# A change to a kernel

A Trainium2 kernel in Tile. Each change is traced through the code before it is run; then its result is given, and at the end why.

## The inputs

From the reference program:

~~~python
kernel_name = 'mk_perceiver_d1_seqx_r2_46bd22'
~~~

The reference program's inputs, by name, type and shape:

~~~text
x: float32 [16, 64, 2048]
ctx_4096: float32 [16, 1601, 2048]
L0_xattn_conv_w: float32 [1, 2, 7]
L0_xattn_bn_gamma: float32 [1]
L0_xattn_bn_beta: float32 [1]
L0_attn_wq: float32 [2048, 2048]
L0_attn_wk: float32 [2048, 512]
L0_attn_wv: float32 [2048, 512]
L0_attn_wo: float32 [2048, 2048]
L0_ffn_gate_w: float32 [8, 2048]
L0_ffn_base_w: float32 [2048, 2048]
L0_ffn_base_b: float32 [2048]
L0_ffn_lora_A: float32 [8, 16, 2048]
L0_ffn_lora_B: float32 [8, 2048, 16]
~~~

## The kernel

This version passes the check below. Parts that the changes do not touch are left out, as marked.

~~~python
from contextlib import ExitStack
import numpy as np
import concourse.bass as bass
import concourse.tile as tile
from concourse import mybir
from concourse._compat import with_exitstack
F32 = mybir.dt.float32
F32R = mybir.dt.float32r
U8 = mybir.dt.uint8
F8 = mybir.dt.float8e4
AF = mybir.ActivationFunctionType
ALU = mybir.AluOpType
AX = mybir.AxisListType
P = 128
B, S, D = 16, 64, 2048
T = B * S
NC = D // P
CTX = 1601
K_TOP = 38
# ... lines 20 to 22 left out
E, R = 8, 16
HALF = T // 2
HB = B // 2
CK = 4
REST = CTX - S
CUT = 53
G = 4
SIGNED = 1, 2, 2, 2
# ... lines 31 to 44 stand in the diff
GONE = float(np.finfo(np.float32).min)
PAD = -3.0e38
C_ID, C_COS, C_SIN, C_MASK, C_ONE, C_SHIFT = 0, 128, 192, 256, 320, 321
N_SHIFT = 390
N_CONST = C_SHIFT + N_SHIFT
def constants():
    c = np.zeros((P, N_CONST), np.float32)
    c[:, C_ID:C_ID + P] = np.eye(P, dtype=np.float32)
    freqs = np.float32(1.0) / np.float32(10000.0) ** (
        np.arange(0, HD, 2, dtype=np.float32) / np.float32(HD))
    ang = np.outer(np.arange(S, dtype=np.float32), freqs.astype(np.float32)).astype(np.float32)
    c[:, C_COS:C_COS + S] = np.tile(np.cos(ang).T, (4, 1))
    sin = np.sin(ang).T
    c[:, C_SIN:C_SIN + S] = np.concatenate([-sin, sin, -sin, sin])
    q = np.arange(P)[:, None] % S
    c[:, C_MASK:C_MASK + S] = np.where(np.arange(S)[None, :] > q, np.float32(-1e30), np.float32(0))
    c[:, C_ONE] = 1.0
# ... lines 62 to 85 stand in the diff
    psj = ctx.enter_context(tc.tile_pool(name="psj", bufs=4, space=PSUM))
    psa = ctx.enter_context(tc.tile_pool(name="psa", bufs=4, space=PSUM))
    dram = ctx.enter_context(tc.tile_pool(name="dram", bufs=1, space=bass.MemoryType.DRAM))
    def bank(name):
        return psa.tile([P, 512], F32, tag="psa", name=name)
    def jbank(name):
        return psj.tile([P, 512], F32, tag="psj", name=name)
    mean_w = const.tile([P, P], F32, name="mean_w")
# ... lines 94 to 98 left out
    csb = const.tile([P, C_SHIFT], F32, name="csb")
    nc.scalar.dma_start(out=csb, in_=cst[:, :C_SHIFT])
    ident = csb[:, C_ID:C_ID + P]
# ... lines 102 to 107 left out
    mean0 = const.tile([P, T], F32, name="mean0")
    mean1 = const.tile([P, HALF], F32, name="mean1")
    rstds = const.tile([P, 2, HALF], F32, name="rstds")
    rs = const.tile([P, 2], F32, name="rs")
# ... lines 112 to 116 left out
    def less_mean(k):
        x = X[0][k]
        pd = bank(f"pd_{k}")
        nc.tensor.matmul(pd, ident, x, start=True, stop=False)
        nc.tensor.matmul(pd, minus, mean0[:, :HALF], start=False, stop=True)
        nc.scalar.copy(x, pd)
    def crucial_any(ap, pooled):
        for b in range(B):
# ... lines 125 to 134 left out
                last = ap.tile([P, 72], F32, tag="last", name=f"any_last_{b}_{k}")
# ... lines 136 to 139 left out
            mk = ap.tile([P, NC, S], U8, tag="mk", name=f"any_mk_{b}", bufs=1)
# ... lines 141 to 152 left out
    def pool_features(f, mk, x, out, eng=nc.vector):
        nc.vector.tensor_tensor(f, mk, x, ALU.mult)
        yield
        for side in range(2):
            for what, op in enumerate((ALU.max, ALU.add)):
                nc.vector.tensor_reduce(out[:, what, side], f, AX.X, op)
                yield
            if side == 0:
                for i in range(0, f.shape[1], 4):
                    part = slice(i, min(i + 4, f.shape[1]))
                    eng.tensor_tensor(f[:, part], x[:, part], f[:, part], ALU.subtract)
                    yield
    def pool_batch(f, mk, x, out, nm):
# ... lines 166 to 177 stand in the diff
        for i in range(0, NC, NC // 2):
            ks = slice(i, i + NC // 2)
            rest = jbank(f"prest_{nm}_{i}").rearrange("p (k c) -> p k c", c=S)
            nc.tensor.matmul(rest, ident, x[:, ks], start=True, stop=False)
            nc.tensor.matmul(rest, minus, f[:, ks], start=False, stop=True)
            yield
            nc.vector.tensor_reduce(out[:, 0, 1, ks], rest, AX.X, ALU.max)
    def crucial(cp, pooled, over, bands, convolve, prefetch, after):
        columns = tc.tile_pool(name="columns", bufs=1)
        close = columns.__exit__
        columns = columns.__enter__()
        group = {}
        def column_tile(nm):
            return columns.tile([P, REST], F32, tag="ctx", name=nm, bufs=CTX_BUFS)
        def load(g):
            b, k = divmod(g * G, NC)
            cs = [column_tile(f"ctx{g}_{i}") for i in range(G)]
            for i in range(G):
                nc.sync.dma_start(out=cs[i], in_=cT[b, (k + i) * P:(k + i + 1) * P, S:])
            group[g] = {"c": cs}
        icst = cp.tile([P, N_IDX], F32, name="icst")
        nc.scalar.dma_start(out=icst, in_=idx)
        quarter = cp.tile([P, P], F8, name="quarter")
        nc.vector.tensor_scalar(quarter, ident, 0.25, None, ALU.mult, saturate=False)
        enc = cp.tile([P, B * NC], F32, name="enc")
        ids = icst[:, I_KB:I_KB + B * NC]
        junk = cp.tile([P, REST], mybir.dt.int8, name="junk")
        batch, pairs = {}, {}
        def load_x(j):
            x = pairs[j] = cp.tile([P, 2, NC, S], F32, tag="xp", name=f"xp{j}", bufs=2)
            n = 2 * P * NC
            nc.sync.dma_start(
                out=x.rearrange("p b k c -> p b (k c)"),
                in_=xr_d[j * n:(j + 1) * n, :].rearrange("(b p k) c -> p b (k c)", p=P, k=NC))
        def ln1(j):
            load_x(j)
            yield from [None] * LATER
            x = pairs[j]
            cols = slice(2 * j * S, 2 * (j + 1) * S)
            rs = rstds.rearrange("p h t -> p (h t)")[:, cols]
# ... lines 218 to 220 left out
            def two(name):
                return bank(name)[:, :2 * S]
            pm = two(f"pm0_{j}")
            for k in range(NC):
                nc.tensor.matmul(pm.rearrange("p (b s) -> p b s", b=2), mean_w, x[:, :, k, :],
                                 start=(k == 0), stop=(k == NC - 1))
                if k % 4 == 3:
# ... lines 228 to 248 stand in the diff
                part = x[:, :, c * CK:(c + 1) * CK, :]
                eng.tensor_tensor(part, part, per_block(rs), ALU.mult)
                yield
        def negated(dst, p, tmp, eng):
            eng.tensor_scalar(tmp, p, 0.0, 1.0 - BELOW, ALU.is_lt, ALU.mult)
            eng.tensor_scalar(tmp, tmp, -1.0, None, ALU.add)
            eng.tensor_tensor(dst, p, tmp, ALU.mult)
        def start_batch(b):
# ... lines 257 to 259 left out
            top = q["top"] = cp.tile([P, NC, 2, 8], F32, tag="top", name=f"top_{b}", bufs=4)
# ... lines 261 to 268 left out
        def signs(out, c, bias, n=REST):
            nc.scalar.activation(junk[:, :n], c, AF.Sign, bias=bias, scale=BELOW, accum_out=out)
        def counts(out, cs, ps, nm):
            n = len(cs)
            pc = bank(f"pc_{nm}")[:, :n * CUT].rearrange("p (i c) -> p i c", i=n)
            for i in range(0, n, 2):
                y = cp.tile([P, 2, REST + 3], F8, tag="cmp", name=f"cmp_{nm}_{i}", bufs=CMP_BUFS)
                both = range(min(2, n - i))
# ... lines 277 to 321 left out
        def picked(m, top, n, nm):
            shape = list(top.shape)
            v = [cp.tile(shape[:2], F32, tag=f"pv{i}_{shape[1]}", name=f"pv{i}_{nm}", bufs=1)
                 for i in range(3)]
            eq, pr = (cp.tile(shape, F32, tag=f"pick{i}_{shape[1]}", name=f"pick{i}_{nm}", bufs=1)
                      for i in range(2))
            nc.vector.tensor_tensor(eq, icst[:, I_1:I_1 + n].unsqueeze(1).to_broadcast(shape),
                                    m.unsqueeze(2).to_broadcast(shape), ALU.is_equal)
            nc.vector.tensor_tensor(pr, eq, top, ALU.mult)
            nc.vector.tensor_reduce(v[0], pr, AX.X, ALU.add)
            nc.vector.tensor_scalar(v[2], m, 0.0, BIG, ALU.is_equal, ALU.mult)
            nc.vector.tensor_tensor(v[0], v[0], v[2], ALU.add)
            nc.vector.tensor_tensor(pr[:, :, 1:], eq[:, :, :n - 1], top[:, :, 1:], ALU.mult)
            nc.vector.tensor_reduce(v[1], pr[:, :, 1:], AX.X, ALU.add)
            return v[0], v[1]
        def end_batch(b):
            q = batch.pop(b)
            s1, s2, n3 = q["s1"], q["s2"], q["n3"]
            eng = nc.gpsimd if b < B - 1 else nc.vector
# ... lines 341 to 350 left out
            th, nxt = picked(m, q["top"][:, :, 0, :], 8, f"{b}")
# ... lines 352 to 358 left out
            if b == B - 1:
                while not go:
                    yield
                nc.vector.tensor_scalar(th_, th, go[0], None, ALU.add)
            else:
                nc.vector.tensor_copy(th_, th)
            mk = cp.tile([P, NC, S], U8, tag="mk", name=f"mk_{b}", bufs=2)
            nc.vector.tensor_tensor(mk, q["cand"], th_.unsqueeze(2).to_broadcast([P, NC, S]),
                                    ALU.is_ge)
            nc.scalar.dma_start(out=m_rows(b), in_=mk)
# ... lines 369 to 440 stand in the diff
                nc.vector.max(out=top[:, j, 0, :8], in_=c[j][:, :S])
                nc.vector.match_replace(out=left, in_to_replace=top[:, j, 0, :8],
                                        in_values=c[j][:, :S], imm_value=GONE)
                nc.vector.max(out=top[:, j, 0, 8:], in_=left)
                negated(top[:, j, 1, :], top[:, j, 0, :], neg[:, j], nc.vector)
            w, cond, other = (t([P, J], nm) for nm in ("w", "cond", "other"))
# ... lines 447 to 466 stand in the diff
                for j in range(J):
# ... lines 468 to 474 stand in the diff
                        nc.vector.tensor_scalar(dst[:, each], nv[:, each], w[:, each], limit,
                                                ALU.add, op)
                if r:
                    for j in range(J):
                        nc.vector.tensor_scalar(alt[:, j], opts[j][:, :, :r], other[:, j:j + 1],
                                                None, ALU.mult)
                    for j in range(J):
                        nc.vector.scalar_tensor_tensor(
                            nxt[:, j], opts[j][:, :, step:], cond[:, j:j + 1], alt[:, j],
# ... lines 484 to 522 stand in the diff
            for _ in range(steps):
                if next(gen, True) is True:
                    return True
            return False
        def urgent(gen):
            while True:
                with tc.high_priority(offset=HURRY):
                    if next(gen, True) is True:
                        return
                yield
        def pooling():
            for b in range(B):
# ... lines 535 to 556 stand in the diff
        for _ in start_batch(0):
            pass
        for g in range(AHEAD):
            load(g)
        norms[0] = ln1(0)
        starting = None
        for g in range(groups + 2):
# ... lines 564 to 582 left out
            for j in list(norms):
                if advance(norms[j], PN):
                    del norms[j]
                    normal.add(j)
            for gen in list(aside):
# ... lines 588 to 612 stand in the diff
    def staged(nm, dt):
        return [pools[0].tile([P, n, HALF], dt, tag=f"stage{i}", name=f"{nm}_s{i}")
                for i, n in enumerate((NC // 2, NC // 4, NC // 4))]
    def in_stage(nm, dt):
        return [t[:, k, :] for t in staged(nm, dt) for k in range(t.shape[1])]
    with tc.tile_pool(name="gate", bufs=1, side="right") as gp:
        pooled = gp.tile([P, 2, 2, NC, B], F32, name="pooled")
        over = gp.tile([P, 1], F32, name="over")
        nc.vector.memset(over, 0.0)
        band = gp.tile([P, 2, 3 * P], F32, name="band")
# ... lines 623 to 625 left out
        part = gp.tile([P, 2], F32, name="part")
# ... lines 627 to 631 left out
        def bands():
            for ch in range(2):
                for t in range(7):
                    yield
                    shift = band_c[:, t:t + 3 * P]
                    w = wsb[:, ch * 7 + t:ch * 7 + t + 1]
                    if t == 0:
                        nc.vector.tensor_scalar(band[:, ch, :], shift, w, None, ALU.mult)
                    else:
                        nc.vector.scalar_tensor_tensor(
# ... lines 642 to 661 stand in the diff
            for what in range(2):
                if what == 0:
                    nc.vector.tensor_reduce(part, z, AX.X, ALU.add)
                else:
                    for side in range(2):
                        nc.vector.tensor_scalar(g2[:, side, :], z[:, side, :],
                                                stat[:, 0, side:side + 1], None, ALU.subtract)
# ... lines 669 to 674 left out
            nc.scalar.activation(rs, stat[:, 1, :], AF.Sqrt, bias=eps)
            nc.vector.reciprocal(rs, rs)
            for side in range(2):
                g = g2[:, side, :]
                nc.vector.tensor_scalar(g, g, rs[:, side:side + 1], gab[:, 0:1],
                                        ALU.mult, ALU.mult)
                nc.vector.tensor_scalar(g, g, gab[:, 1:2], 0.0, ALU.add, ALU.max)
            nc.scalar.activation(g2, g2, AF.Sigmoid)
            nc.vector.tensor_tensor(gate[:, 0], gate[:, 0], gate[:, 1], ALU.subtract)
        X, kept = [], []
# ... lines 685 to 736 stand in the diff
    tp = ctx.enter_context(tc.tile_pool(name="tp", bufs=2))
    def split(hi, lo, src):
        nc.scalar.copy(hi, src)
        nc.vector.tensor_tensor(lo, src, hi.bitcast(F32), ALU.subtract)
    def weights(src, nm, after=None):
        raw = wp.tile([P, 512], F32, tag="raw", name=f"w_{nm}", bufs=4)
        if after is not None:
            nc.vector.tensor_copy(raw[:, :1], after)
        nc.sync.dma_start(out=raw, in_=src)
        hi = wp.tile([P, 512], F32R, tag="hi", name=f"wh_{nm}", bufs=4)
        lo = wp.tile([P, 512], F32R, tag="lo", name=f"wl_{nm}")
# ... lines 748 to 756 left out
    def project(wsrc, xs, nm, last=True, order=""):
        out = jbank(f"pp_{nm}")
        w = {}
        for n, step in enumerate(ORDER[order]):
# ... lines 761 to 763 left out
            hi, lo = w[c]
# ... lines 765 to 775 left out
    def mixed(h, k, acc):
        u = tp.tile([P, HALF], F32, tag="ta", name=f"u_{h}_{k}")
        mk = masks[h][:, :, k, :]
        u3 = u.rearrange("p (b s) -> p b s", s=S)
        if h == 0 and k % 3 == 0:
            g1, g0 = (gate[:, s, k, :HB].unsqueeze(2).to_broadcast([P, HB, S]) for s in range(2))
            nc.vector.tensor_tensor(u3, mk, g1, ALU.mult)
            nc.vector.tensor_tensor(u3, u3, g0, ALU.add)
        else:
            for b in range(HB):
                g1, g0 = (gate[:, s, k, h * HB + b:h * HB + b + 1] for s in range(2))
                if b < 4:
                    nc.scalar.activation(u3[:, b], mk[:, b], AF.Identity, bias=g0, scale=g1)
                else:
                    nc.vector.tensor_scalar(u3[:, b], mk[:, b], g1, g0, ALU.mult, ALU.add)
        x = X[h][k]
        (nc.vector if h or k < 3 or k % 2 else nc.gpsimd).tensor_tensor(u, u, rstds[:, h, :], ALU.mult)
        nc.vector.scalar_tensor_tensor(x, u, 1.0, x, ALU.add, ALU.mult)
        nc.sync.dma_start(out=y_d[h][k], in_=x)
        sq = tp.tile([P, HALF], F32, tag="tb", name=f"sq1_{h}_{k}")
        nc.scalar.activation(sq, x, AF.Square)
        for sums, v in zip(acc, (sq, x)):
# ... lines 798 to 804 stand in the diff
        t = tp.tile([P, HALF], F32, tag="ta", name=f"m2_{h}")
        nc.vector.tensor_tensor(t, mean1, mean1, ALU.mult)
        nc.vector.tensor_tensor(t, pv, t, ALU.subtract)
        nc.scalar.activation(t, t, AF.Sqrt, bias=eps)
        nc.vector.reciprocal(rstd, t)
    def normed(h, i, k, x, low_d):
        t = tp.tile([P, HALF], F32, tag="ta", name=f"xn{h}_{k}")
        lo = tp.tile([P, HALF], F32R, tag="tb", name=f"xl{h}_{k}")
        nc.vector.tensor_tensor(t, x, mean1, ALU.subtract)
        nc.vector.tensor_tensor(t, t, rstds[:, h, :], ALU.mult)
        hi = slot(i, k, f"xh{h}", F32R)
# ... lines 816 to 823 left out
    def rotated(p, nm, dst=None):
# ... lines 825 to 832 left out
        dst = t if dst is None else dst
        nc.vector.tensor_tensor(dst, t, sw, ALU.add)
        return dst
    def keys_values0():
        pk = [bank(f"pk0_{m}") for m in range(4)]
        pv = [jbank(f"pv0_{m}") for m in range(2)]
        pm, ps = jbank("pm1_0"), jbank("ps0")
        acc = [tp.tile([P, HALF], F32, tag="sc", name="acc0")]
        cols = [slice(m * P, (m + 1) * P) for m in range(4)]
        passes = (0, 0), (1, 0), (0, 1)
        ws = {}
        def both(k):
            late = rs[:, :1] if k < 2 else None
# ... lines 846 to 852 stand in the diff
                both(k + 1)
            w, wv_ = ws.pop(k)
            for i in range(2):
                nc.tensor.matmul(pm, mean_r, x[i], start=(k + i == 0), stop=(k == NC - 1 and i == 1))
# ... lines 857 to 878 left out
        nc.scalar.activation(by, by, AF.Sqrt, bias=eps)
        nc.vector.reciprocal(by, by)
        diag = tp.tile([P, 4, P], F32, tag="ph", name="diag")
# ... lines 882 to 891 left out
        KV = kvp.tile([P, 2, 4, HALF], F32, tag="kv", name="KV0")
        V, KT = KV[:, 0], KV[:, 1]
# ... lines 894 to 911 left out
    def keys_values(h, xs):
        KV = kvp.tile([P, 2, 4, HALF], F32, tag="kv", name=f"KV{h}")
        V, KT = KV[:, 0], KV[:, 1]
        for nm, src in (("k", wk), ("v", wv)):
# ... lines 916 to 988 left out
        def transpose(y, e):
            nm = f"{h}_{kp}_{y}_{e}"
            if e == 0:
                chances[y] = tp.tile([P, 2, HB, P], F32R, tag="pt", name=f"pt{h}_{kp}_{y}", bufs=1)
            sc = scores.pop((y, e))
            for b0 in range(0, HB, 4):
                ph = tp.tile([P, 4, 2, S], F32R, tag="ph", name=f"ph_{nm}_{b0}")
                split(ph[:, :, 0, :], ph[:, :, 1, :], sc[:, b0:b0 + 4])
                ppt = bank(f"ppt_{nm}_{b0}").rearrange("p (b n) -> p b n", n=P)
                for b in range(4):
                    nc.tensor.matmul(ppt[:, b, :], ph[:, b].rearrange("p x s -> p (x s)"),
                                     ident_r, start=True, stop=True)
                nc.scalar.copy(chances[y][:, e, b0:b0 + 4, :], ppt)
# ... lines 1002 to 1046 left out
        nc.tensor.matmul(pm, mean_w, acc, start=True, stop=True)
        nc.scalar.copy(mean1, pm)
        acc = tp.tile([P, HALF], F32, tag="sc", name=f"acc4_{h}")
# ... lines 1050 to 1057 left out
        pv = bank(f"pv3_{h}")
        nc.tensor.matmul(pv, mean_w, acc, start=True, stop=True)
        nc.scalar.activation(rstd, pv, AF.Sqrt, bias=eps)
# ... lines 1061 to 1067 left out
    raw = tp.tile([P, NC, E], F32, tag="ta", name="gw_raw")
    nc.scalar.dma_start(out=raw, in_=gw.rearrange("p (k e) -> p k e", e=E))
    split(GW[:, :, 0], GW[:, :, 1], raw)
    def experts(h, xs):
        NT = HALF // P
        pg = bank(f"pg{h}")
        for part in range(2):
# ... lines 1075 to 1089 left out
        two = tp.tile([P, NT, 8], F32, name=f"two{h}", tag="two", bufs=1)
# ... lines 1091 to 1119 left out
        both = tp.tile([P, 2, HALF], F32R, tag="pt", name=f"parts{h}", bufs=1)
# ... lines 1121 to 1123 left out
    def ffn(h, xs, low):
        cols = slice(h * HALF, (h + 1) * HALF)
# ... lines 1126 to 1141 left out
    masks = M, tp.tile([P, HB, NC, S], U8, tag="pt", name="M1", bufs=1)
    meanwhile = []
    def between(n):
        for _ in range(n):
            if meanwhile and next(meanwhile[0], True) is True:
                meanwhile.pop(0)
    def second_half():
# ... lines 1149 to 1155 stand in the diff
        nc.tensor.matmul(pq, mean_w, sums[0], start=True, stop=True)
        nc.tensor.matmul(pm, mean_w, sums[1], start=True, stop=True)
        moments(1, pm, pq)
        for k in range(NC):
            yield
            HI[1].append(normed(1, 1, k, X[1][k], l_d[0]))
    meanwhile.append(second_half())
    V, KT = keys_values0()
    QS, KS, VS = (t.rearrange("p k t -> p (k t)") for t in staged("QKV", F32R))
    QS = QS.rearrange("p (e y b r s) -> p e y b r s", e=2, y=2, b=HB, r=2)
    KS = KS.rearrange("p (e b x s) -> p e b x s", e=2, b=HB, x=2)
    VS = VS.rearrange("p (b x n) -> p b x n", b=HB, x=2)
    for h in range(2):
        if h:
            lower(l_d[0])
            V, KT = keys_values(1, (HI[1], LO))
# ... lines 1172 to 1175 left out
    for h in range(2):
# ... lines 1177 to 1180 left out
        acc = tp.tile([P, HALF], F32, tag="sc", name=f"acc3_{h}")
# ... lines 1182 to 1189 left out
def blocks(w):
    k, m = w.shape
    return w.reshape(k // P, P, m // P, P).transpose(2, 1, 0, 3).reshape(m // P, P, k)
def rotary(w, reps):
    v = w.reshape(D, KP, 2, reps, HD // 2, 2)
    return v.transpose(0, 1, 3, 2, 5, 4).reshape(D, NKV * reps * HD)
def kernel(x, ctx_4096, L0_xattn_conv_w, L0_xattn_bn_gamma, L0_xattn_bn_beta, L0_attn_wq,
           L0_attn_wk, L0_attn_wv, L0_attn_wo, L0_ffn_gate_w, L0_ffn_base_w, L0_ffn_base_b,
           L0_ffn_lora_A, L0_ffn_lora_B):
# ... lines 1199 to 1206 stand in the diff
        "cst": constants(),
        "cw": a(L0_xattn_conv_w).reshape(1, 14),
        "gamma": a(L0_xattn_bn_gamma).reshape(1, 1),
        "beta": a(L0_xattn_bn_beta).reshape(1, 1),
# ... lines 1211 to 1216 stand in the diff
        "wo": blocks(a(L0_attn_wo).reshape(KP, 2, REPS, HD, D).transpose(0, 2, 1, 3, 4)
                     .reshape(D, D)),
        "gw": a(L0_ffn_gate_w).reshape(E, NC, P).transpose(2, 1, 0).reshape(P, NC * E),
        "bw": blocks(a(L0_ffn_base_w).T),
        "bb": a(L0_ffn_base_b).reshape(NC, P).T,
        "la": blocks(a(L0_ffn_lora_A).reshape(E * R, D).T)[0],
        "lb": a(L0_ffn_lora_B).transpose(0, 2, 1).reshape(E * R, D),
# ... lines 1224 to 1226 left out
    for name, v in ins.items():
        arrays[f"in_{name}_dram"] = v = np.ascontiguousarray(v)
        args.append(nc.dram_tensor(f"in_{name}_dram", v.shape, mybir.dt.from_np(v.dtype),
                                   kind="ExternalInput").ap())
    args.append(nc.dram_tensor("out_0_dram", (D, T), F32, kind="ExternalOutput").ap())
# ... lines 1232 to 1235 left out
~~~

## The check

Each version is built for the chip and then run in the instruction-level simulator with its race detector on. The run must end, and the outputs must be finite and agree with the reference within bounds. A version can fail by a data race, a semaphore race, a deadlock, NaN or inf, wrong values, a read of memory that it has not written, or a refusal by the build. The simulator fills memory that was never written with NaN and refuses most reads of bytes that still belong to an earlier tile. Tile gives a tile its slot at its first write; tiles of one tag take their slots in the order in which the code first writes them, while other ready work may be reordered; a deadlock over slots is found when the kernel is built.

## Change 1, to the kernel above

~~~diff
--- before.py
+++ after.py
@@ -31,14 +31,15 @@
 CMP_BUFS = 2
 SM = 2
 LATER = 6
-PATIENCE = 8
 PN, PA = 3, 3
-CTX_BUFS = 17
+CTX_BUFS = 16
 AHEAD = 2
-SEARCHED = (0, 6, 2), (6, 11, 2), (11, 16, 2)
+J = 3
 B_Q, B_O = 2, 3
+ON_POOL = 5
+ROUND = 1.5 * 2.0 ** 23
 HURRY = 500
-ON_ACT = 740, 1000
+ON_ACT = 1000
 BELOW = 1.0 - 2.0 ** -24
 EPS = 1e-5
 BIG = float(np.finfo(np.float32).max)
@@ -62,24 +63,23 @@
     p = np.arange(P)
     c[p, C_SHIFT + p + 131] = 1.0
     return c
-I_1, I_P, I_MUL, I_ADD, I_KB, I_ROW = 0, 16, 18, 34, 50, 50 + B * NC
-N_IDX = I_ROW + B * NC
+I_1, I_P, I_TO, I_MUL, I_ADD, I_KB = 0, 16, 17, 17 + 2 * J, 33 + 2 * J, 49 + 2 * J
+N_IDX = I_KB + B * NC
 def numbers():
     c = np.zeros((P, N_IDX), np.float32)
     c[:, I_1:I_1 + 16] = np.arange(1, 17)
     p = np.arange(P)[:, None]
     c[:, I_P:I_P + 1] = p
-    c[:, I_P + 1:I_P + 2] = B * P * NC + p
+    spare = (B * NC + np.arange(J)) * P + p
+    c[:, I_TO:I_MUL] = np.concatenate([p * NC - spare, spare], 1)
     signed = np.arange(NC) % G < np.repeat(SIGNED, G)
     c[:, I_MUL:I_MUL + NC] = np.where(signed, 1 / 8, 1)
     c[:, I_ADD:I_ADD + NC] = np.where(signed, REST / 8, 0)
-    n = np.arange(B * NC)[None, :]
-    c[:, I_KB:I_KB + B * NC] = n + 1
-    c[:, I_ROW:] = (n // NC * P + p) * NC + n % NC - (B * P * NC + p)
+    c[:, I_KB:] = np.arange(1, B * NC + 1)
     return c
 @with_exitstack
 def block_kernel(ctx: ExitStack, tc: tile.TileContext, xT, cT, cst, cw, gamma, beta,
-                 idx, cc, xr_d, wq, wk, wv, wo, gw, bw, bb, la, lb, outT):
+                 idx, cc, xr_d, xg, wq, wk, wv, wo, gw, bw, bb, la, lb, outT):
     nc = tc.nc
     PSUM = bass.MemoryType.PSUM
     const = ctx.enter_context(tc.tile_pool(name="const", bufs=1))
@@ -166,12 +166,12 @@
         nc.vector.tensor_tensor(f, mk, x, ALU.mult)
         yield
         nc.vector.tensor_reduce(out[:, 0, 0], f, AX.X, ALU.max)
-        sums = jbank(f"psum_{nm}").rearrange("p (i k c) -> p i k c", i=2, k=NC)
-        n = S // 4
+        sums = jbank(f"psum_{nm}")[:, :256].rearrange("p (i k c) -> p i k c", i=2, c=8)
+        n = S // 8
         for i, v in enumerate((f, x)):
-            for c in range(4):
+            for c in range(8):
                 nc.tensor.matmul(sums[:, i], ident, v[:, :, c * n:(c + 1) * n],
-                                 start=(c == 0), stop=(c == 3))
+                                 start=(c == 0), stop=(c == 7))
         yield
         nc.vector.tensor_reduce(out[:, 1], sums, AX.X, ALU.add)
         nc.vector.tensor_tensor(out[:, 1, 1], out[:, 1, 1], out[:, 1, 0], ALU.subtract)
@@ -228,21 +228,29 @@
                     yield
             nc.scalar.copy(mean0[:, cols], pm)
             yield
-            pv = two(f"pv0_{j}")
+            sq = two(f"sq0_{j}")
             for c in range(NC // CK):
                 eng = nc.gpsimd if c % 2 else nc.vector
                 part = x[:, :, c * CK:(c + 1) * CK, :]
                 eng.tensor_tensor(part, part, per_block(mean0[:, cols]), ALU.subtract)
-                sq = cp.tile([P, 2, CK, S], F32, tag="sq", name=f"sq0_{j}_{c}", bufs=1)
-                nc.scalar.activation(sq, part, AF.Square)
-                for i in range(CK):
-                    nc.tensor.matmul(pv.rearrange("p (b s) -> p b s", b=2), mean_w, sq[:, :, i, :],
-                                     start=(c == 0 and i == 0),
-                                     stop=(c == NC // CK - 1 and i == CK - 1))
+                for k in range(c * CK, (c + 1) * CK):
+                    for b in range(2):
+                        nc.tensor.matmul(sq[b * S:(b + 1) * S, :S], x[:, b, k, :], x[:, b, k, :],
+                                         start=(k == 0), stop=(k == NC - 1))
                 yield
+            diag = cp.tile([P, 2 * S], F32, tag="diag", name=f"diag{j}", bufs=1)
+            nc.vector.tensor_tensor(diag.rearrange("p (b s) -> p b s", b=2),
+                                    sq[:, :S].unsqueeze(1).to_broadcast([P, 2, S]),
+                                    ident.rearrange("p (b s) -> p b s", b=2), ALU.mult)
+            pv = two(f"pv0_{j}")
+            nc.tensor.matmul(pv, mean_w, diag, start=True, stop=True)
             std = cp.tile([P, 2 * S], F32, tag="std", name=f"std{j}", bufs=1)
             nc.scalar.activation(std, pv, AF.Sqrt, bias=eps)
             nc.vector.reciprocal(rs, std)
+            for i, v in enumerate((mean0[:, cols], rs)):
+                nc.scalar.dma_start(
+                    out=st_d[2 * j * NC:2 * (j + 1) * NC, i, :].rearrange("(b k) s -> k b s", k=NC),
+                    in_=v[:NC].rearrange("p (b s) -> p b s", b=2))
             yield
             for c in range(NC // CK):
                 eng = nc.gpsimd if c % 2 else nc.vector
@@ -369,72 +377,47 @@
             yield
             f = cp.tile([P, NC, S], F32, tag="f", name=f"f_{b}", bufs=1)
             yield from pool_batch(f, mk, pairs[b // 2][:, b % 2], pooled[:, :, :, :, b], b)
-        def rest_of(unit):
-            b0, b1, J = SEARCHED[unit]
-            nb = b1 - b0
-            n = nb * NC
-            pause = [None] * (PATIENCE if b1 < B else 1)
-            cols = slice(b0 * NC, b1 * NC)
+        def scaled(side):
+            return 1.0 / (K_TOP, S - K_TOP)[side]
+        def search_again():
             def t(shape, nm, dt=F32):
-                return cp.tile(shape, dt, tag=f"r_{nm}", name=f"r_{nm}_{b0}", bufs=1)
-            e8 = t([P, 8], "e8")
-            nc.vector.max(out=e8, in_=enc[:, cols])
+                return cp.tile(shape, dt, tag=f"r_{nm}", name=f"r_{nm}", bufs=1)
+            e8, some = t([P, 8], "e8"), t([P, J], "some")
+            nc.vector.max(out=e8, in_=enc)
+            row, rowf = t([P, J, 3], "row", mybir.dt.int32), t([P, J, 4], "rowf")
+            n, at, bf, to = (rowf[:, :, i] for i in range(4))
+            nc.vector.tensor_scalar(n, e8[:, :J], -1.0, 0.0, ALU.add, ALU.max)
+            nc.vector.tensor_scalar(at, n, float(P), icst[:, I_P:I_P + 1], ALU.mult, ALU.add)
+            nc.vector.tensor_copy(row[:, :, :2], rowf[:, :, :2])
+            c = [t([P, CTX], f"c{j}") for j in range(J)]
+            xr, st = t([P, J, S], "xr"), t([P, J, 2, S], "st")
+            def gather(out, src, j, i):
+                nc.gpsimd.indirect_dma_start(
+                    out=out, out_offset=None, in_=src,
+                    in_offset=bass.IndirectOffsetOnAxis(ap=row[:, j, i:i + 1], axis=0))
+            for j in range(J):
+                gather(c[j], cT.rearrange("b l c -> (b l) c"), j, 1)
+            for j in range(J):
+                gather(xr[:, j], xg, j, 1)
+                gather(st[:, j].rearrange("p i s -> p (i s)"), st_d.rearrange("n i s -> n (i s)"),
+                       j, 0)
+            after(c[J - 1])
+            zero = t([P, 1], "zero")
+            nc.vector.tensor_scalar(zero, row[:, J - 1, 1:2], 0.0, None, ALU.mult)
+            go.append(zero)
+            e_, eq, keep = t([P, J], "e"), t([P, J, B * NC], "eq"), t([P, B * NC], "keep")
+            nc.vector.tensor_scalar(e_, e8[:, :J], zero, None, ALU.add)
             nc.vector.tensor_tensor(over, over, e8[:, J:J + 1], ALU.max)
-            eq = t([P, J, nb, NC], "eq")
-            row, rowf = t([P, J, 3], "row", mybir.dt.int32), t([P, J, 3], "rowf")
-            c = [t([P, CTX], f"c{j}") for j in range(J)]
-            xr = t([P, J, S], "xr")
-            tmp = t([P, n], "tmp")
-            for j in range(J):
-                e = e8[:, j:j + 1]
-                nc.vector.tensor_scalar(rowf[:, j, 0:1], e, -1.0, 0.0, ALU.add, ALU.max)
-                nc.vector.tensor_scalar(rowf[:, j, 0:1], rowf[:, j, 0:1], float(P),
-                                        icst[:, I_P:I_P + 1], ALU.mult, ALU.add)
-            nc.vector.tensor_copy(row[:, :, 0], rowf[:, :, 0])
-            for j in range(J):
-                at = bass.IndirectOffsetOnAxis(ap=row[:, j, 0:1], axis=0)
-                nc.gpsimd.indirect_dma_start(
-                    out=c[j], out_offset=None,
-                    in_=cT.rearrange("b l c -> (b l) c"), in_offset=at)
-            if b1 == B:
-                after(c[J - 1])
-                zero = t([P, 1], "zero")
-                nc.vector.tensor_scalar(zero, row[:, J - 1, 0:1], 0.0, None, ALU.mult)
-                go.append(zero)
-            for j in range(J):
-                ej = eq[:, j].rearrange("p b k -> p (b k)")
-                nc.vector.tensor_scalar(ej, ids[:, cols], e8[:, j:j + 1], None, ALU.is_equal)
-                nc.vector.tensor_tensor(tmp, ej, icst[:, I_ROW + b0 * NC:I_ROW + b1 * NC],
-                                        ALU.mult)
-                nc.vector.tensor_reduce(rowf[:, j, 1:2], tmp, AX.X, ALU.add)
-                nc.vector.tensor_scalar(rowf[:, j, 1:2], rowf[:, j, 1:2],
-                                        icst[:, I_P + 1:I_P + 2], None, ALU.add)
-            nc.vector.tensor_scalar(rowf[:, :, 2], rowf[:, :, 1], float(-b0 * P * NC), None, ALU.add)
-            nc.vector.tensor_copy(row[:, :, 1:], rowf[:, :, 1:])
-            for j in range(J):
-                nc.gpsimd.indirect_dma_start(
-                    out=xr[:, j, :], out_offset=None, in_=xr_d,
-                    in_offset=bass.IndirectOffsetOnAxis(ap=row[:, j, 1:2], axis=0))
-            eb = t([P, J, nb], "eb")
-            nc.vector.tensor_reduce(eb, eq, AX.X, ALU.add)
+            nc.vector.tensor_scalar(some, e8[:, :J], 0.0, None, ALU.is_gt)
+            nc.vector.tensor_scalar(bf, n, 1.0 / NC, (1.0 - NC) / (2 * NC), ALU.mult, ALU.add)
+            nc.vector.tensor_scalar(bf, bf, ROUND, None, ALU.add)
+            nc.vector.tensor_scalar(bf, bf, -ROUND, None, ALU.add)
+            nc.vector.scalar_tensor_tensor(to, bf, float((P - 1) * NC), n, ALU.mult, ALU.add)
+            nc.vector.tensor_tensor(to, to, icst[:, I_TO:I_TO + J], ALU.add)
+            nc.vector.tensor_tensor(to, to, some, ALU.mult)
+            nc.vector.tensor_tensor(to, to, icst[:, I_TO + J:I_MUL], ALU.add)
+            nc.vector.tensor_copy(row[:, :, 2], to)
             yield
-            def normalize():
-                mine = t([P, nb, S], "wide")
-                st = t([P, J, 2, S], "st")
-                tc_ = slice(b0 * S, b1 * S)
-                for j in range(J):
-                    for i, src in enumerate(
-                            (mean0[:, tc_], rstds.rearrange("p h t -> p (h t)")[:, tc_])):
-                        nc.vector.tensor_tensor(
-                            mine, src.rearrange("p (b s) -> p b s", s=S),
-                            eb[:, j].unsqueeze(2).to_broadcast([P, nb, S]), ALU.mult)
-                        nc.vector.tensor_reduce(st[:, j, i], mine.rearrange("p b s -> p s b"),
-                                                AX.X, ALU.add)
-                    yield
-                nc.vector.tensor_tensor(xr, xr, st[:, :, 0], ALU.subtract)
-                nc.vector.tensor_tensor(xr, xr, st[:, :, 1], ALU.mult)
-            normal_ = normalize()
-            yield from pause
             top = t([P, J, 2, 16], "top")
             left, neg = t([P, S], "left"), t([P, J, 16], "neg")
             for j in range(J):
@@ -447,20 +430,17 @@
             na, nv = t([P, J], "na"), t([P, J], "nv")
             nc.vector.memset(w, 0.0)
             opts = [top[:, j, :, :15] for j in range(J)]
-            on_act = ON_ACT[b1 == B]
-            cut = S + on_act
+            cut = S + ON_ACT
             for step in (8, 4, 2, 1):
-                yield from pause
-                if step < 8:
-                    next(normal_, None)
+                yield
                 r = step - 1
                 if r:
                     nxt, alt = t([P, J, 2, r], f"opt{step}"), t([P, J, 2, r], f"alt{step}")
                 for j in range(J):
                     p, each = opts[j][:, :, r:step], slice(j, j + 1)
-                    y = cp.tile([P, REST], F8, tag="cmp", name=f"r_y_{b0}_{step}_{j}",
+                    y = cp.tile([P, REST], F8, tag="cmp", name=f"r_y_{step}_{j}",
                                 bufs=CMP_BUFS)
-                    signs(na[:, each], c[j][:, S:cut], p[:, 1, :], on_act)
+                    signs(na[:, each], c[j][:, S:cut], p[:, 1, :], ON_ACT)
                     nc.vector.tensor_scalar(y[:, :CTX - cut], c[j][:, cut:], p[:, 0, :], None,
                                             ALU.is_gt, op1=ALU.add, accum_out=nv[:, each],
                                             saturate=False)
@@ -468,7 +448,7 @@
                     each = slice(j, j + 1)
                     nc.vector.scalar_tensor_tensor(nv[:, each], na[:, each], 0.5, nv[:, each],
                                                    ALU.mult, ALU.add)
-                limit = K_TOP - step - on_act / 2
+                limit = K_TOP - step - ON_ACT / 2
                 for dst, op in ((other, ALU.is_gt), (cond, ALU.is_le)):
                     for j in range(J):
                         each = slice(j, j + 1)
@@ -484,39 +464,52 @@
                             ALU.mult, ALU.add)
                     opts = [nxt[:, j] for j in range(J)]
                 nc.vector.scalar_tensor_tensor(w, cond, float(step), w, ALU.mult, ALU.add)
-            while not finished.issuperset(range(b0, b1)):
-                yield
-            th, nx = picked(w, top[:, :, 0, :], 16, f"r{b0}")
+            th, nx = picked(w, top[:, :, 0, :], 16, "again")
             mk = t([P, J, S], "mk", U8)
+            puts = []
             for j in range(J):
                 nc.vector.tensor_scalar(mk[:, j], c[j][:, :S], th[:, j:j + 1], None, ALU.is_ge)
-                nc.gpsimd.indirect_dma_start(
-                    out=m_d[unit], out_offset=bass.IndirectOffsetOnAxis(ap=row[:, j, 2:3], axis=0),
+                put = nc.gpsimd.indirect_dma_start(
+                    out=m_d, out_offset=bass.IndirectOffsetOnAxis(ap=row[:, j, 2:3], axis=0),
                     in_=mk[:, j, :], in_offset=None)
+                for other_ in puts:
+                    tc.declare_no_dep(put.ins, other_.ins, reason="other rows")
+                puts.append(put)
+            load_masks(kept[0], 0, nc.gpsimd)
             yield
-            f, vals = t([P, J, S], "f"), t([P, 2, 2, J], "vals")
-            for _ in pool_features(f, mk, xr, vals):
-                pass
-            part = pooled[:, :, :, :, b0:b1].rearrange("p a s k b -> p (a s) b k")
-            here = t([P, 4, nb, NC], "wide")
-            for j in range(J):
-                yield
-                v4 = vals[:, :, :, j].rearrange("p a s -> p (a s)")
-                nc.vector.tensor_tensor(
-                    here.rearrange("p a b k -> p a (b k)"),
-                    eq[:, j].rearrange("p b k -> p (b k)").unsqueeze(1).to_broadcast([P, 4, n]),
-                    v4.unsqueeze(2).to_broadcast([P, 4, n]), ALU.mult)
-                nc.vector.tensor_scalar(eq[:, j], eq[:, j], 0.0, None, ALU.is_equal)
-                nc.vector.tensor_tensor(part, part, eq[:, j].unsqueeze(1).to_broadcast(
-                    [P, 4, nb, NC]), ALU.mult)
-                nc.vector.tensor_tensor(part, part, here, ALU.add)
-            bad, some = t([P, J], "bad"), t([P, J], "some")
+            bad = t([P, J], "bad")
             nc.vector.tensor_tensor(bad, th, nx, ALU.is_equal)
             nc.vector.scalar_tensor_tensor(bad, w, 15.0, bad, ALU.is_equal, ALU.max)
-            nc.vector.tensor_reduce(some, eb, AX.X, ALU.add)
             nc.vector.tensor_tensor(bad, bad, some, ALU.mult)
             for j in range(J):
                 nc.vector.tensor_tensor(over, over, bad[:, j:j + 1], ALU.max)
+            f, vals = t([P, J, S], "f"), t([P, 2, 2, J], "vals")
+            nc.vector.tensor_tensor(xr, xr, st[:, :, 0], ALU.subtract)
+            nc.vector.tensor_tensor(xr, xr, st[:, :, 1], ALU.mult)
+            for _ in pool_features(f, mk, xr, vals):
+                pass
+            for side in range(2):
+                v = vals[:, 1, side]
+                nc.vector.tensor_scalar(v, v, scaled(side), None, ALU.mult)
+            while B - 1 not in finished:
+                yield
+            for j in range(J):
+                nc.vector.tensor_scalar(eq[:, j], ids, e_[:, j:j + 1], None, ALU.is_equal)
+            nc.vector.tensor_scalar(keep, enc, zero, None, ALU.is_equal)
+            for what in range(2):
+                for side in range(2):
+                    part = pooled[:, what, side].rearrange("p k b -> p b k")
+                    nc.vector.scalar_tensor_tensor(
+                        part, part, scaled(side) if what else 1.0,
+                        keep.rearrange("p (b k) -> p b k", k=NC), ALU.mult, ALU.mult)
+            for what in range(2):
+                for side in range(2):
+                    part = pooled[:, what, side].rearrange("p k b -> p b k")
+                    for j in range(J):
+                        nc.vector.scalar_tensor_tensor(
+                            part, eq[:, j].rearrange("p (b k) -> p b k", k=NC),
+                            vals[:, what, side, j:j + 1], part, ALU.mult, ALU.add)
+                convolve(what)
         groups, per = B * NC // G, NC // G
         aside = []
         def advance(gen, steps=1):
@@ -535,22 +528,18 @@
                 while b not in ended or b // 2 not in normal:
                     yield
                 steps = end_batch(b)
-                if b == B - 1:
-                    steps = urgent(steps)
-                next(steps)
-                yield
-                next(steps)
+                for _ in range(2):
+                    with tc.high_priority(offset=HURRY if b == B - 1 else 0):
+                        next(steps)
+                    yield
                 flagged.add(b)
                 yield from steps
                 finished.add(b)
                 yield
         def searches():
-            for unit, (_, b1, _) in enumerate(SEARCHED):
-                while b1 - 1 not in flagged or b1 == B and B not in flagged:
-                    yield
-                yield from rest_of(unit) if b1 < B else urgent(rest_of(unit))
-                if unit == len(SEARCHED) - 2:
-                    convolve(0, b1)
+            while B not in flagged:
+                yield
+            yield from urgent(search_again())
         ended, normal, flagged, finished = (set() for _ in range(4))
         norms, go = {}, []
         aside += [pooling(), searches(), bands]
@@ -588,25 +577,22 @@
                 if advance(gen, PA):
                     aside.remove(gen)
         close(None, None, None)
-        prefetch()
+        with tc.high_priority(offset=3 * HURRY):
+            prefetch()
         flagged.add(B)
         while aside:
             for gen in list(aside):
                 if advance(gen):
                     aside.remove(gen)
-    m_d = [dram.tile([(B - b0) * P * NC + P, S], U8, name=f"m_d{b0}") for b0, _, _ in SEARCHED]
+    m_d = dram.tile([B * P * NC + J * P, S], U8, name="m_d")
+    st_d = dram.tile([B * NC, 2, S], F32, name="st_d")
     def m_rows(b):
-        u = max(i for i, unit in enumerate(SEARCHED) if unit[0] <= b)
-        b -= SEARCHED[u][0]
-        return m_d[u][b * P * NC:(b + 1) * P * NC, :].rearrange("(p k) c -> p k c", k=NC)
-    def load_masks(dst, h):
-        for u, (b0, b1, _) in enumerate(SEARCHED):
-            lo, hi = max(b0, h * HB), min(b1, (h + 1) * HB)
-            if lo < hi:
-                nc.sync.dma_start(
-                    out=dst[:, lo - h * HB:hi - h * HB].rearrange("p b k c -> p b (k c)"),
-                    in_=m_d[u][(lo - b0) * P * NC:(hi - b0) * P * NC, :].rearrange(
-                        "(b p k) c -> p b (k c)", p=P, k=NC))
+        return m_d[b * P * NC:(b + 1) * P * NC, :].rearrange("(p k) c -> p k c", k=NC)
+    def load_masks(dst, h, eng=nc.sync):
+        eng.dma_start(
+            out=dst.rearrange("p b k c -> p b (k c)"),
+            in_=m_d[h * HB * P * NC:(h + 1) * HB * P * NC, :].rearrange(
+                "(b p k) c -> p b (k c)", p=P, k=NC))
     pools = []
     def slot(i, k, nm, dt):
         return (pools[0] if i else spool).tile([P, HALF], dt, tag=f"s{i}_{k}", name=f"{nm}_{k}")
@@ -642,20 +628,13 @@
                             band[:, ch, :], shift, w, band[:, ch, :], ALU.mult, ALU.add)
         pz = bank("pz")
         pz4 = pz.rearrange("p (s k b) -> p s k b", s=2, k=NC)
-        def convolve(b0, b1):
-            v = pooled[:, :, :, :, b0:b1]
-            for side, n in ((0, K_TOP), (1, S - K_TOP)):
-                nc.vector.tensor_scalar(v[:, 1, side], v[:, 1, side], 1.0 / S, S / n,
-                                        ALU.mult, ALU.mult)
-            out = pz4[:, :, :, b0:b1]
-            for ch in range(2):
-                nc.tensor.matmul(out, band[:, ch, P:2 * P], v[:, ch],
-                                 start=(ch == 0), stop=False)
-            for ch in range(2):
-                nc.tensor.matmul(out[:, :, :NC - 1], band[:, ch, :P], v[:, ch, :, 1:],
-                                 start=False, stop=False)
-                nc.tensor.matmul(out[:, :, 1:], band[:, ch, 2 * P:], v[:, ch, :, :NC - 1],
-                                 start=False, stop=(ch == 1))
+        def convolve(what):
+            v = pooled[:, what]
+            nc.tensor.matmul(pz4, band[:, what, P:2 * P], v, start=(what == 0), stop=False)
+            nc.tensor.matmul(pz4[:, :, :NC - 1], band[:, what, :P], v[:, :, 1:],
+                             start=False, stop=False)
+            nc.tensor.matmul(pz4[:, :, 1:], band[:, what, 2 * P:], v[:, :, :NC - 1],
+                             start=False, stop=(what == 1))
         def gates():
             g2 = gate.rearrange("p s k b -> p s (k b)")
             z = pz.rearrange("p (s n) -> p s n", s=2)
@@ -685,52 +664,59 @@
         def prefetch():
             pools.append(ctx.enter_context(tc.tile_pool(name="big", bufs=1)))
             pools.append(ctx.enter_context(tc.tile_pool(name="kvp", bufs=1)))
-            X.extend((in_stage("X0", F32), [slot(1, k, "X1", F32) for k in range(NC)]))
-            both = pools[1].tile([P, 4 * P * NC // 2], F32, tag="kv", name="kept")
-            M = both[:, :2048].bitcast(U8).rearrange("p (b k c) -> p b k c", b=HB, k=NC)
-            sums = both[:, 2048:3072].rearrange("p (i n) -> p i n", i=2)
-            kept.extend((M, sums, both))
+            x1 = [slot(1, k, "X1", F32) for k in range(NC)]
+            X.extend((in_stage("X0", F32), x1))
+            tile_ = pools[1].tile([P, 4 * P * NC // 2], F32, tag="kv", name="kept")
+            M = tile_[:, :2048].bitcast(U8).rearrange("p (b k c) -> p b k c", b=HB, k=NC)
+            sums = tile_[:, 2048:3072].rearrange("p (i n) -> p i n", i=2)
+            kept.extend((M, sums))
             load_half(0, range(NC // 2))
+            for k in range(NC // 2):
+                less_mean(k)
         def load_half(h, ks):
             for k in ks:
                 nc.sync.dma_start(out=X[h][k], in_=xT[k * P:(k + 1) * P,
                                                      h * HALF:(h + 1) * HALF])
         def after(c):
-            _, sums, both = kept
-            for v in (both[:, :3072].rearrange("p (i n) -> p i n", i=6),):
-                nc.vector.tensor_copy(
-                    v[:, :, :1], c[:, :1].unsqueeze(1).to_broadcast([P, v.shape[1], 1]))
             for n, v in enumerate(X[0][NC // 2:] + X[1]):
                 (nc.gpsimd if n % 2 else nc.vector).tensor_copy(v[:, :1], c[:, :1])
             load_half(0, range(NC // 2, NC))
-            load_masks(kept[0], 0)
-            for i, w in enumerate((wk, wv)):
-                for k in range(NC):
-                    raw = X[1][k]
-                    nc.sync.dma_start(out=raw, in_=w[k])
-                    if k == 0:
-                        nc.gpsimd.tensor_copy(sums[:, i], raw)
-                    else:
-                        nc.gpsimd.tensor_tensor(sums[:, i], sums[:, i], raw, ALU.add)
+            for k in range(NC // 2, NC):
+                if k < NC - ON_POOL:
+                    less_mean(k)
+                else:
+                    nc.gpsimd.tensor_tensor(X[0][k], X[0][k], mean0[:, :HALF], ALU.subtract)
+            psum, total = jbank("wsum"), kept[1][:, 0]
+            for k in range(NC):
+                nc.sync.dma_start(out=X[1][k], in_=wv[k])
+                nc.tensor.matmul(psum, ident, X[1][k], start=(k == 0), stop=(k == NC - 1))
+            for k in range(NC):
+                nc.sync.dma_start(out=X[1][k], in_=wk[k])
+                if k:
+                    nc.gpsimd.tensor_tensor(total, total, X[1][k], ALU.add)
+                else:
+                    nc.gpsimd.tensor_copy(total, X[1][k])
+            nc.scalar.copy(kept[1][:, 1], psum)
             load_half(1, range(NC))
         with tc.tile_pool(name="count", bufs=1, side="right") as cp:
             crucial(cp, pooled, over, bands(), convolve, prefetch, after)
-        (big, kvp), (M, wsum, _) = pools, kept
-        for k in range(NC):
-            less_mean(k)
-        pany = bank("pany")
-        nc.tensor.matmul(pany[:1, :1], over, csb[:, C_ONE:C_ONE + 1], start=True, stop=True)
-        some = gp.tile([1, 1], mybir.dt.int32, name="some")
-        nc.vector.tensor_copy(some, pany[:1, :1])
-        last = SEARCHED[-1][0]
-        again = nc.values_load(some, min_val=0, max_val=P)
+        (big, kvp), (M, wsum) = pools, kept
+        with tc.high_priority(offset=2 * HURRY):
+            pany = bank("pany")
+            nc.tensor.matmul(pany[:1, :1], over, csb[:, C_ONE:C_ONE + 1], start=True, stop=True)
+            some = gp.tile([1, 1], mybir.dt.int32, name="some")
+            nc.vector.tensor_copy(some, pany[:1, :1])
+            again = nc.values_load(some, min_val=0, max_val=P)
         with tc.If(again > 0):
             with tc.tile_pool(name="again", bufs=2) as ap:
                 crucial_any(ap, pooled)
             load_masks(M, 0)
-            convolve(0, last)
+            for side, n in enumerate((K_TOP, S - K_TOP)):
+                v = pooled[:, 1, side]
+                nc.vector.tensor_scalar(v, v, 1.0 / n, None, ALU.mult)
+            for what in range(2):
+                convolve(what)
         with tc.high_priority(offset=2 * HURRY):
-            convolve(last, B)
             gates()
     spool = ctx.enter_context(tc.tile_pool(name="spool", bufs=1))
     wp = ctx.enter_context(tc.tile_pool(name="wp", bufs=3))
@@ -798,7 +784,8 @@
             if k == 0:
                 nc.gpsimd.tensor_copy(sums, v)
             else:
-                nc.gpsimd.tensor_tensor(sums, sums, v, ALU.add)
+                add = nc.gpsimd.tensor_tensor(sums, sums, v, ALU.add)
+        return add.ins if k else None
     def moments(h, pm, pv):
         rstd = rstds[:, h, :]
         nc.scalar.copy(mean1, pm)
@@ -846,7 +833,11 @@
             ws[k] = weights(wk[k], f"k0_{k}", late), weights(wv[k], f"v0_{k}", late)
         both(0)
         for k in range(NC):
-            mixed(0, k, acc)
+            add = mixed(0, k, acc)
+            if k:
+                with tc.issue_after(add):
+                    for i in range(2 * k - 2, 2 * k) if k < 9 else ():
+                        nc.gpsimd.tensor_tensor(X[1][i], X[1][i], mean0[:, HALF:], ALU.subtract)
             x = HI[0][k], LO[:, k, :]
             split(*x, X[0][k])
             if k + 1 < NC:
@@ -1149,7 +1140,6 @@
         sums = [tp.tile([P, HALF], F32, tag="sc", name=f"acc1_{i}") for i in range(2)]
         for k in range(NC):
             x = X[1][k]
-            nc.gpsimd.tensor_tensor(x, x, mean0[:, HALF:], ALU.subtract)
             mixed(1, k, sums)
             yield
         pq, pm = bank("pq1_1"), bank("pm1_1")
@@ -1199,8 +1189,8 @@
     import concourse.bacc as bacc
     from concourse.bass_utils import run_bass_kernel_spmd
     a = np.asarray
-    rows = np.zeros((B * D + P, S), np.float32)
-    rows[:B * D] = a(x).reshape(B, S, NC, P).transpose(0, 3, 2, 1).reshape(B * D, S)
+    x4 = a(x).reshape(B, S, NC, P)
+    rows, cols = (x4.transpose(0, *o, 1).reshape(B * D, S) for o in ((3, 2), (2, 3)))
     ins = {
         "xT": a(x).reshape(T, D).T,
         "cT": a(ctx_4096).transpose(0, 2, 1),
@@ -1211,6 +1201,7 @@
         "idx": numbers(),
         "cc": a(ctx_4096)[:, :S, :].reshape(B, S, NC, P).transpose(0, 3, 2, 1).reshape(B, P, NC * S),
         "xr": rows,
+        "xg": cols,
         "wq": blocks(rotary(a(L0_attn_wq), REPS)),
         "wk": rotary(a(L0_attn_wk), 1).reshape(NC, P, NKV * HD),
         "wv": a(L0_attn_wv).reshape(NC, P, NKV * HD),
~~~

### Trace

1. The diff in order.
 - Constants: `CTX_BUFS` 17 to 16; one search with `J = 3`; `ROUND`, `ON_POOL`.
 - `numbers()`: new `I_TO` columns, `I_ROW` dropped.
 - `pool_batch`: sums in 256 columns of a psj bank, eight slices.
 - `ln1`: variance from a Gram diagonal in psa bank `sq0_j`; statistics stored to `st_d`.
 - `rest_of` becomes `search_again`: gathers from `cT`, `xg` and `st_d`, and `declare_no_dep` between the puts into `m_d`.
 - `pooling` and `searches`: new waiting conditions.
 - `m_d` is one DRAM tile; `st_d` is new; `load_masks` takes an engine.
 - `convolve(what)` covers all batches of `pz`.
 - `prefetch`/`after`: `less_mean` moved in, `wsum` summed on PE.
 - `mixed` returns an instruction; the X[1] subtraction moves under `issue_after`.
 - Host: `xr` loses its spare rows, `xg` added.

2. Index table. With J=3, `I_TO`=17, `I_MUL`=17+6=23, `I_ADD`=33+6=39, `I_KB`=49+6=55, and the width is 55+256. `c[:, I_TO:I_MUL]` takes two [128,3] blocks, which is six columns. These agree.

3. Row arithmetic. For e=1, n=0. For b=7, k=15, n=127: `bf` = 127/16 - 15/32 = 7.469, and adding and removing 1.5·2^23 leaves 7. For b=15, k=0: 15 - 0.469 rounds to 15. Then `to` = b·2032 + n = b·2048 + k, plus p·16, which is the row of `m_rows` ("(p k) c"). With `some`=0 it becomes spare = (256+j)·128+p. The largest is 258·128+127 = 33151, and `m_d` has 32768+384 = 33152 rows. In bounds.

4. Gather rows. `at` = n·128+p ≤ 32767. `cT` flattened is b·2048+k·128+p, and `cols` transposed (0,2,3,1) is b,k,p,s: the same row. `st_d` is indexed by n = b·16+k and written by "(b k) s -> k b s" from 16 partitions holding equal values (`mean_w` output is the same on each partition). Pairs j=0..7 write rows 0–255, so nothing read is unwritten.

5. Gram diagonal in one bank. Could the two groups with `start=(k == 0)` clear each other? b=0 writes partitions 0–63 and b=1 writes 64–127. The Trainium skill's PSUM page states that a first matmul clears bits for the bank only on the 32-partition quadrants it writes; quadrants 0–1 and 2–3 are disjoint. Output start 64 is a legal column tile. `diag` multiplies column s by `ident` at b·64+s, keeping entry (b·64+s, s) only; `mean_w` sums partitions into the variance. All 64×64 entries per half are written, so no NaN meets a zero. Only one operand of the multiply is in PSUM. The suspicion closes.

6. `pool_batch`. `sums[:, i]` is 16×8 = 128 columns, i=0 and i=1 in disjoint columns, groups one after the other. The second start clears bits, not data, and the first group is complete by then. Reducing eight columns gives [P,2,16], the shape of `out[:, 1]`.

7. `convolve`. `what=0` opens with `start=True` over all 512 columns of `pz`; the following five matmuls accumulate. `pooled[:, what]` is scaled beforehand: `scaled(side)` for sums, 1.0 for maxima. `keep` is one where `enc` is zero, and `eq` adds `vals` where ids match. An absent candidate has e=0 while ids begin at 1, so it adds zero. In the `If` branch `pooled` is scaled again after `crucial_any` and `pz` restarts. Band generation needs about fourteen advances, long before the end.

8. Does `search_again` read `enc` before batch 15 wrote it? The old gate `b1 - 1 not in flagged` is gone; only `B not in flagged` remains. `flagged.add(B)` follows the 66 trips. With `PA` 3 and four groups to a batch, pooling gets twelve advances per batch; the printed path uses two, a few inside `end_batch`, four in `pool_batch` and one at the end. If batch 15 is marked ended in the last trip, three advances carry it past both `next(steps)`, and round 1 steps `pooling` before `searches`. The ending lines (564–582) are left out; the printed lines show no missing writer.

9. Could `m_rows(15)` be traced after the puts and overwrite them? The wait for `finished` before the puts went. Search segment 1 appends `go`; segment 2 reaches step 8; segments 3–5 trace steps 8, 4 and 2; segment 6 traces step 1, then the puts. Pooling at `while not go` leaves it in round 2 and traces the mask DMA there, four rounds ahead. Tile then orders the indirect write after it. The later `while B - 1 not in finished` still guards `pooled`.

10. `declare_no_dep` between the puts. Can two hit one row? For one partition the nonzero top-8 values of `enc` are distinct n+1; different partitions differ in p; spares differ in j. So all rows are disjoint, as the DMA rule on unique scatter indices requires within each put. `load_masks(kept[0], 0, nc.gpsimd)` reads rows written by all three puts. Queue order would not suffice, since the Trainium skill's DMA page says DMAs on one queue are not ordered; the completion waits Tile draws must cover all three. Only put-to-put edges are waived in print; the reader's edges are not.

11. Prefetch and X. `less_mean` covers k 0–7 in `prefetch`, 8–10 in `after`, and GpSimd subtracts 11–15: sixteen once each, and the old loop is deleted. X lives in SBUF, legal for GpSimd; PSUM `wsum` is read by ScalarE. Each X[1][k] is loaded with wv, read by PE, then wk, read by GpSimd, then x; all are tile accesses with tracked hazards. `wsum` holds one of four psj banks, and its inputs depend on the gather, not on batch 15's `pool_batch`, so no slot cycle appears.

12. X[1] mean. k=1..8 gives i=0..15, each once. Could `second_half` start earlier? Its two "sc" accumulators compete with live `acc0` in a pool of two, so it cannot run inside that loop. The removed subtraction is replaced exactly.

13. Space. Growth: third `c` 6404, `eq` 2304, `keep` 1024, `diag`, `st` and others about 2000. Freed: `sq` 2048, `wide` 1536, `I_ROW` 1024, `tmp` 384, one column buffer 6148. By these figures the net is some 600 bytes; the total cannot be formed from the printed lines.

14. Weighing. No certain fault follows. The riskiest new access is the unordered puts followed by the mask load; the distinct rows of step 10 and the untouched reader edges close it. Timing of batch 15 and space remain smaller doubts. The forecast is a pass.

Verdict before the run: it passes the check (chance of passing: 72 in 100).

### Result

The version passed the check.

## Why change 1 passed

A near version failed with a data race:

~~~text
PsumBankConflict: PSUM bank conflict (core 0): PE WRITE(pv0_0_976) and the earlier PE WRITE(pv0_0_976) both use PSUM bank 4, partitions 0-31, and nothing orders them: the earlier instruction is PE instruction #919 and engine PE is only synchronized with PE instructions through #802. PSUM collision: two Tensor Engine matmuls from different row tiles (stationary operands at SBUF partitions 0 and 64, tiling mode 64x128) write the same PSUM bank quadrant (partitions 0-127 and 0-127) without ordering. The PE array runs different row tiles of one tiling mode concurrently; on trn2 this is NRT error 1004 (PSUM_COLLISION) at 4 or more fp32 columns per matmul and silently wrong sums at 1-2 columns.
[cut]
~~~

From that version to this one (the hunks that bear on the fault; 8 others are left out):

~~~diff
--- before.py
+++ after.py
@@ -205,6 +204,4 @@
         junk = cp.tile([P, REST], mybir.dt.int8, name="junk")
         batch, pairs = {}, {}
-        twice = cp.tile([P, S], F32, name="twice")
-        nc.vector.tensor_tensor(twice, ident[:, :S], ident[:, S:], ALU.add)
         def load_x(j):
             x = pairs[j] = cp.tile([P, 2, NC, S], F32, tag="xp", name=f"xp{j}", bufs=2)
@@ -242,10 +239,10 @@
                                          start=(k == 0), stop=(k == NC - 1))
                 yield
-            diag = cp.tile([P, S], F32, tag="diag", name=f"diag{j}", bufs=1)
-            nc.vector.tensor_tensor(diag, sq[:, :S], twice, ALU.mult)
+            diag = cp.tile([P, 2 * S], F32, tag="diag", name=f"diag{j}", bufs=1)
+            nc.vector.tensor_tensor(diag.rearrange("p (b s) -> p b s", b=2),
+                                    sq[:, :S].unsqueeze(1).to_broadcast([P, 2, S]),
+                                    ident.rearrange("p (b s) -> p b s", b=2), ALU.mult)
             pv = two(f"pv0_{j}")
-            for b in range(2):
-                rows = slice(b * S, (b + 1) * S)
-                nc.tensor.matmul(pv[:, rows], mean_w[rows], diag[rows], start=True, stop=True)
+            nc.tensor.matmul(pv, mean_w, diag, start=True, stop=True)
             std = cp.tile([P, 2 * S], F32, tag="std", name=f"std{j}", bufs=1)
             nc.scalar.activation(std, pv, AF.Sqrt, bias=eps)
~~~

The tightest place is `ln1`'s variance, where matmuls share a PSUM bank.

The passing line is `nc.tensor.matmul(pv, mean_w, diag, start=True, stop=True)`. `diag` is widened to `[P, 2 * S]`, and `ident` blanks the other half's partitions. One matmul with stationary rows on all 128 partitions therefore serves both batches, with no second row tile.

The near version kept `diag` at `[P, S]` and looped `matmul(pv[:, rows], mean_w[rows], diag[rows], ...)`. Its stationary operands start at SBUF partitions 0 and 64, and both write the bank of `pv0_0`. The message names this: row tiles in tiling mode 64x128, one bank, nothing ordering them. Disjoint columns do not help. The rule stands in the message and on the PSUM page: different row tiles may not access one bank at the same time, and software must order them. Tile leaves two TensorE writes in queue order only.

The Gram matmuls also share a bank, `sq[b * S:(b + 1) * S, :S]`, but they contract all 128 partitions and differ in output start, 0 or 64. They are column tiles on separate quadrants. The PSUM page allows that, and a start clears bits only on the quadrants written.

The mask puts waived by `declare_no_dep` are safe because their rows are disjoint.

The trace in hindsight. The forecast was right. Step 5 decided it for the Gram bank, with quadrants 0–1 and 2–3 disjoint. It took the `mean_w` matmul for its arithmetic only and did not ask about its row tiling, the point on which the near version failed.

Step 12's ground for "so it cannot run inside that loop" is false. The tag "sc" has two slots and `acc0` holds one, so `acc1_0` could take the other. In `mixed` the update of `x` also comes before the first write to `sums`. The calls that advance `second_half` are left out.

Step 1 is loose where it gives `pooling` a new waiting condition: `while b not in ended or b // 2 not in normal` stands unchanged, and what differs is the priority around its steps and one more `yield` before `flagged.add(b)`.

Step 8 rested on left-out lines for when batch 15 ends. Step 13 could not form a total; the build's success settles space. The pass settles both doubts for the simulator; the chip is not run.

To carry over. When one matmul is split into matmuls whose stationary operands start at different SBUF partitions, check that they do not write one PSUM bank quadrant in one tiling mode without ordering, even in disjoint columns; splitting by output partitions at multiples of 32 instead gives column tiles on separate quadrants.
